# A change to a kernel

A Trainium2 kernel in raw Bass. Each change is traced through the code before it is run; then its result is given, and at the end why.

## The inputs

The reference program's inputs, by name, type and shape:

~~~text
L0_attn_seq: float32 [2, 1024, 128]
L0_attn_W_delta: float32 [128, 128]
L0_attn_b_delta: float32 [128]
L0_attn_W_value: float32 [128, 128]
L0_attn_b_value: float32 [128]
L0_ffn_weight: float32 [128, 128]
L0_ffn_alpha: float32 [1]
L0_ffn_bias: float32 [128]
L1_attn_W_Q: float32 [8, 128, 16]
L1_attn_W_K: float32 [8, 128, 16]
L1_attn_W_V: float32 [8, 128, 16]
L1_attn_W_G: float32 [128, 128]
L1_attn_W_O: float32 [128, 128]
L1_attn_gn_weight: float32 [128]
L1_attn_gn_bias: float32 [128]
L1_ffn_w_gate: float32 [128, 8]
L1_ffn_w_noise: float32 [128, 8]
L1_ffn_Wd: float32 [8, 128, 64]
L1_ffn_bd: float32 [8, 64]
L1_ffn_Wu: float32 [8, 64, 128]
L1_ffn_bu: float32 [8, 128]
~~~

## The kernel

This version passes the check below. Parts that the changes do not touch are left out, as marked.

~~~python
from contextlib import ExitStack
import numpy as np
import concourse.bass as bass
from concourse import mybir
F32 = mybir.dt.float32
ALU = mybir.AluOpType
ACT = mybir.ActivationFunctionType
AX = mybir.AxisListType
P = 128
BATCH, SEQ, DIM = 2, 1024, 128
PAIRS = SEQ // P
HEADS, HEAD = 8, 16
CHUNK = 64
CHUNKS = P // CHUNK
STRIPES = 4
EXPERTS, NECK = 8, 64
DOWN = EXPERTS * NECK // P
EPS = 1e-5
LAG = 3
PEEL = 3
W_PARTS = [("delta", DIM), ("value", DIM), ("ffn", DIM), ("b_delta", 1), ("b_value", 1), ("b_ffn", 1),
           ("alpha", 1)]
V_PARTS = [("qk", 2 * DIM), ("v", DIM), ("g_logit", DIM + EXPERTS), ("o", DIM),
           ("down", EXPERTS * NECK), ("up", DOWN * DIM), ("b_down", DOWN), ("b_up", DIM),
           ("gn_w", DIM), ("gn_b", DIM)]
C_PARTS = [("identity", P), ("causal", CHUNK), ("same_head", DIM), ("even_head", 1), ("odd_head", 1),
           ("descending", BATCH * EXPERTS)]
def columns(parts):
    at, out = 0, {}
    for name, n in parts:
        out[name] = (at, at + n)
        at += n
    return out, at
W_AT, W_N = columns(W_PARTS)
V_AT, V_N = columns(V_PARTS)
C_AT, C_N = columns(C_PARTS)
def constants():
# ... lines 38 to 40 left out
    put("identity", np.eye(P))
    put("causal", np.arange(CHUNK)[None, :] >= (r % CHUNK)[:, None])
    put("same_head", (r // HEAD)[:, None] == (np.arange(DIM) // HEAD)[None, :])
    put("even_head", (r // HEAD % 2 == 0)[:, None])
    put("odd_head", (r // HEAD % 2 == 1)[:, None])
    put("descending", np.tile(np.arange(EXPERTS, 0, -1), BATCH)[None, :])
# ... lines 47 to 56 left out
    both = np.stack([grow, 1.0 / grow], 1)
# ... lines 58 to 60 left out
def two_layers(nc, x, w0, w1, const, tables, gate_rows, out):
    with ExitStack() as ctx:
        def sb(name, *shape):
            return ctx.enter_context(nc.sbuf_tensor(name, [P, *shape], F32))
        def sem(name):
            return ctx.enter_context(nc.semaphore(name))
# ... lines 67 to 73 left out
        W = {k: w0_sb[:, a:b] for k, (a, b) in W_AT.items()}
        V = {k: w1_sb[:, a:b] for k, (a, b) in V_AT.items()}
        C = {k: c_sb[:, a:b] for k, (a, b) in C_AT.items()}
# ... lines 77 to 86 left out
        moments0 = sb("moments0", BATCH, 2)
        var0 = sb("var0", BATCH)
        rstd0 = sb("rstd0", BATCH)
# ... lines 90 to 104 left out
        xn1T = sb("xn1T", BATCH * P)
        xn1T_twice = sb("xn1T_twice", BATCH * CHUNKS, 2, CHUNK)
        by_cos = sb("by_cos", BATCH, 2 * DIM)
        by_sin = sb("by_sin", BATCH, 2 * DIM)
        qk = sb("qk", BATCH, 2, DIM)
        v_twice = sb("v_twice", BATCH, CHUNKS, DIM)
        v_split = sb("v_split", BATCH, CHUNKS, DIM)
        qT = sb("qT", BATCH * P)
        kT = sb("kT", BATCH, CHUNKS, 2, CHUNK)
        sig_g = sb("sig_g", BATCH, DIM)
        g_silu = sb("g_silu", BATCH, PAIRS, DIM)
# ... lines 116 to 130 left out
        gated_h = sb("gated_h", DOWN, BATCH * P)
        masked = sb("masked", STRIPES, BATCH, CHUNKS, CHUNK)
        state_a = sb("state_a", BATCH, DIM)
        state_b = sb("state_b", BATCH, DIM)
# ... lines 135 to 146 left out
        update = sb("update", BATCH, DIM)
        ps = ctx.enter_context(nc.psum_tensor("ps", [P, 8, 512], F32))
# ... lines 149 to 157 left out
        bank_s = ps[:, 7, 0:256]
        scores = ps[:, 3:7, 0:256]
        names = """x_first x_rest w0_in w1_in const_in tab_in ones_set zeros_set carry_set state_set v_split_set
            neg_half_set abs_sum_r abs_total threshold_m threshold_r above_r below_r tern_sign tern_r neg_b_r
# ... lines 162 to 165 left out
            first2_r hot2_r margin_r share1_r share2_r part1_r part2_r gates_r gates_T gatesT_r gate_rows_w
            gate_wide_in down_z0 down_z1 hidden_r0 hidden_r1 gated_h_r moe_z scores_z masked_r state_k0
            state_b_r state_k1 state_a_r y_z y_sum_r y_mid_r y_sq_r y_var_r y_vare_r y_rstd_r y_norm_r y_w_r y_b_r
            gated_y_r gated_y_T gated_yT_r ret_z sig_moe_r moe_silu_r update_r out_r out_w""".split()
        S = {n: sem(n) for n in names}
        def live(p):
            return not isinstance(p, int) or 0 <= p < PAIRS
        def first(p):
            return isinstance(p, int) and p == 0
        def at_least(p, n):
            return not isinstance(p, int) or p >= n
        def through(p):
            return min(p + 1, PAIRS) if isinstance(p, int) else p + 1
        def all_steps(engine, step):
            for s in range(-1, PEEL):
                step(s)
            with engine.Fori(PEEL + 2, PAIRS + 1) as count:
                step(count - 2)
            for s in range(PAIRS - 1, PAIRS + LAG):
                step(s)
        def pair(buffer, b, p):
            return buffer[:, b, p, :] if isinstance(p, int) else buffer[:, b, bass.ds(p, 1), :]
        def both(buffer, p):
            return buffer[:, :, p, :] if isinstance(p, int) else buffer[:, :, bass.ds(p, 1), :]
        block = ctx.enter_context(nc.Block())
        @block.sync
        def _(sp):
            x_in = x.rearrange("b (p t) d -> t b p d", t=P)
            sp.dma_start(x_sb[:, :, 0:1, :], x_in[:, :, 0:1, :]).then_inc(S["x_first"], 16)
            sp.dma_start(w0_sb[:], w0).then_inc(S["w0_in"], 16)
            sp.dma_start(x_sb[:, 0, 1:PAIRS, :], x_in[:, 0, 1:PAIRS, :]).then_inc(S["x_rest"], 16)
            sp.dma_start(x_sb[:, 1, 1:PAIRS, :], x_in[:, 1, 1:PAIRS, :]).then_inc(S["x_rest"], 16)
            sp.dma_start(w1_sb[:], w1).then_inc(S["w1_in"], 16)
            sp.dma_start(tab[:], tables).then_inc(S["tab_in"], 16)
            def spread_gates(p):
                sp.wait_ge(S["gatesT_r"], p + 1)
                if not first(p):
                    sp.wait_ge(S["gate_wide_in"], p * 32)
                sp.dma_start(gate_rows, gatesT[0:EXPERTS, :]).then_inc(S["gate_rows_w"], 16)
                sp.wait_ge(S["gate_rows_w"], p * 16 + 16)
                if not first(p):
                    sp.wait_ge(S["gated_h_r"], p)
                rows = gate_rows.rearrange("(c h) t -> h c t", h=2)
                for h in range(2):
                    src = rows[h].rearrange("(o c) t -> o c t", o=1).to_broadcast([NECK, DOWN, BATCH * P])
                    sp.dma_start(gate_wide[NECK * h:NECK * (h + 1)], src).then_inc(S["gate_wide_in"], 16)
            def store(p):
                sp.wait_ge(S["out_r"], p + 1)
                o = out.rearrange("b (p t) d -> t b p d", t=P)
                for b in range(BATCH):
                    if isinstance(p, int):
                        dst = o[:, b, p, :]
                    else:
                        dst = o[:, b, bass.ds(p, 1), :]
                    sp.dma_start(dst, pair(out_sb, b, p)).then_inc(S["out_w"], 16)
            def step(s):
                if live(s - 2):
                    spread_gates(s - 2)
                if live(s - 3):
                    store(s - 3)
            all_steps(sp, step)
            sp.wait_ge(S["out_w"], 16 * BATCH * PAIRS)
        @block.tensor
        def _(pe):
# ... lines 230 to 236 left out
            def turn_y(p):
                pe.wait_ge(S["gated_y_r"], p + 1)
                pe.wait_ge(S["moe_silu_r"], p + 1)
                for b in range(BATCH):
                    mm = pe.transpose(bank_t[:, half(b)], gated_y[:, b, :], C["identity"])
                mm.then_inc(S["gated_y_T"], 1)
            def turn_x(p):
                pe.wait_ge(S["xn0_r"], p + 1)
                if at_least(p, 2):
                    pe.wait_ge(S["xn1T_r"], p - 1)
                if at_least(p, 4):
                    pe.wait_ge(S["update_r"], p - 3)
                for b in range(BATCH):
                    mm = pe.transpose(bank_x[:, half(b)], xn0[:, b, :], C["identity"])
                mm.then_inc(S["xn0_T"], 1)
            def output(p):
                pe.wait_ge(S["gated_yT_r"], p + 1)
                for b in range(BATCH):
                    mm = pe.matmul(bank_t[:, half(b)], gated_yT[:, half(b)], V["o"], start=True, stop=True)
                mm.then_inc(S["ret_z"], 1)
            def project0(p):
                pe.wait_ge(S["xn0T_r"], p + 1)
                if first(p):
                    pe.wait_ge(S["w0_in"], 16)
                if not first(p):
                    pe.wait_ge(S["x1_r"], p)
                pe.matmul(bank_dv[:, 0:256], W["delta"], xn0T[:], start=True, stop=True)
                pe.matmul(bank_dv[:, 256:512], W["value"], xn0T[:], start=True, stop=True).then_inc(S["dv_z"], 1)
            def project_ffn(p):
                if first(p):
                    pe.wait_ge(S["tern_r"], 1)
                if at_least(p, 2):
                    pe.wait_ge(S["g_silu_r"], p - 1)
                    pe.wait_ge(S["logits_r"], p - 1)
                pe.matmul(bank_f[:, 0:256], w_tern[:], xn0T[:], start=True, stop=True).then_inc(S["ffn_z"], 1)
            def turn_gated0(p):
                pe.wait_ge(S["gated0_r"], p + 1)
                for b in range(BATCH):
                    mm = pe.transpose(bank_dv[:, half(b)], gated0[:, half(b)], C["identity"])
                mm.then_inc(S["gated0_T"], 1)
            def turn_x1(p):
                pe.wait_ge(S["xn1_r"], p + 1)
                pe.wait_ge(S["xn0T_r"], through(p + 1))
                if at_least(p, 3):
                    pe.wait_ge(S["update_r"], p - 2)
                for b in range(BATCH):
                    mm = pe.transpose(bank_t[:, half(b)], xn1[:, b, :], C["identity"])
                mm.then_inc(S["xn1_T"], 1)
            def project_qk(p):
                if first(p):
                    pe.wait_ge(S["w1_in"], 16)
                pe.wait_ge(S["xn1T_r"], p + 1)
                if not first(p):
                    pe.wait_ge(S["hidden_r1"], p)
                    pe.wait_ge(S["masked_r"], 2 * p)
                for b in range(BATCH):
                    mm = pe.matmul(bank_qk[:, b * 256:b * 256 + 256], xn1T[:, half(b)], V["qk"],
                                   start=True, stop=True)
                mm.then_inc(S["qk_z"], 1)
            def project_vg(p):
                pe.wait_ge(S["xn1T_twice_r"], p + 1)
                for b in range(BATCH):
                    for k in range(CHUNKS):
                        n = b * CHUNKS + k
                        mm = pe.matmul(bank_v[:, n * DIM:(n + 1) * DIM], xn1T_twice[:, n, :, :].rearrange("p h t -> p (h t)"),
                                       V["v"], start=True, stop=True)
                mm.then_inc(S["v_z"], 1)
                pe.wait_ge(S["ffn_silu_r"], through(p + 1))
                if not first(p):
                    pe.wait_ge(S["gatesT_r"], p)
                for b in range(BATCH):
                    mm = pe.matmul(g_logits[:, b, :], xn1T[:, half(b)], V["g_logit"], start=True, stop=True)
                mm.then_inc(S["g_z"], 1)
            def turn_qk(p):
                pe.wait_ge(S["qk_r"], p + 1)
                for i in range(2):
                    for b in range(BATCH):
                        mm = pe.transpose(bank_qkT[:, (2 * i + b) * P:(2 * i + b + 1) * P], qk[:, b, i, :],
                                          C["identity"])
                mm.then_inc(S["qk_T"], 1)
            def experts_down(p):
                for c in range(DOWN):
                    if c == 2:
                        pe.wait_ge(S["v_split_r"], p + 1)
                    bank = (bank_qk, bank_v)[c // 2]
                    mm = pe.matmul(bank[:, (c % 2) * 256:(c % 2) * 256 + 256], V["down"][:, c * P:(c + 1) * P],
                                   xn1T[:], start=True, stop=True)
                    if c % 2:
                        mm.then_inc(S[f"down_z{c // 2}"], 1)
            def turn_gates(p):
                pe.wait_ge(S["gates_r"], p + 1)
                pe.wait_ge(S["g_silu_r"], p + 1)
                pe.wait_ge(S["ffn_silu_r"], through(p + 2))
                for b in range(BATCH):
                    mm = pe.transpose(bank_f[0:EXPERTS, half(b)], gates[:, b, :], C["identity"])
                mm.then_inc(S["gates_T"], 1)
            def score(p, n):
                b, k = divmod(n, CHUNKS)
                if n == 0:
                    pe.wait_ge(S["qT_r"], p + 1)
                    pe.wait_ge(S["kT_r"], p + 1)
                    pe.wait_ge(S["hidden_r1"], p + 1)
                    if not first(p):
                        pe.wait_ge(S["y_mid_r"], p)
                for i in range(STRIPES):
                    rows = slice(32 * i, 32 * i + 32)
                    at = n * CHUNK
                    mm = pe.matmul(scores[:, i, at:at + CHUNK], kT[rows, b, k, :, :], qT[rows, at:at + CHUNK],
                                   start=True, stop=True, tile_position=(32 * i, 0))
                if n == BATCH * CHUNKS - 1:
                    mm.then_inc(S["scores_z"], 1)
            def add_to_state(p, k):
                rows = slice(64 * k, 64 * k + 64)
                if k == 0:
                    pe.wait_ge(S["v_twice_r"], p + 1)
                    if first(p):
                        pe.wait_ge(S["state_set"], 1)
                    else:
                        pe.wait_ge(S["state_a_r"], p)
                else:
                    pe.wait_ge(S["state_b_r"], p + 1)
                for b in range(BATCH):
                    mm = pe.matmul(bank_s[:, b * DIM:(b + 1) * DIM], qk[rows, b, 1, :], v_twice[rows, b, k, :],
                                   start=False, stop=False, skip_group_check=True, tile_position=(64 * k, 0))
                mm.then_inc(S[f"state_k{k}"], 1)
            def read_out(p, k):
                if k == 0:
                    pe.wait_ge(S["masked_r"], 2 * p + 2)
                    pe.wait_ge(S["v_split_r"], p + 1)
                rows = slice(64 * k, 64 * k + 64)
                state = (state_a, state_b)[k]
                for b in range(BATCH):
                    at = b * P + k * CHUNK
                    pe.matmul(bank_y[rows, b * DIM:(b + 1) * DIM], qT[:, at:at + CHUNK], state[:, b, :],
                              start=True, stop=False, skip_group_check=True)
                    for i in range(STRIPES):
                        mm = pe.matmul(bank_y[rows, b * DIM + 32 * i:b * DIM + 32 * i + 32],
                                       masked[:, i, b, k, :], v_split[:, b, k, 32 * i:32 * i + 32],
                                       start=False, stop=(i == STRIPES - 1), skip_group_check=True)
                if k == CHUNKS - 1:
                    mm.then_inc(S["y_z"], 1)
            def experts_up(p, b):
                if b == 0:
                    pe.wait_ge(S["gated_h_r"], p + 1)
                    pe.wait_ge(S["xn1T_r"], through(p + 2))
                    pe.wait_ge(S["xn0T_r"], through(p + 3))
                    if isinstance(p, int) and p > 0:
                        pe.wait_ge(S["update_r"], p)
                o = bank_x[:, half(b)]
                for c in range(DOWN):
                    pe.matmul(o, gated_h[:, c, half(b)], V["up"][:, c * DIM:(c + 1) * DIM],
                              start=(c == 0), stop=False)
                mm = pe.matmul(o, gatesT[0:EXPERTS, half(b)], V["b_up"][0:EXPERTS, :], start=False, stop=True)
                if b == BATCH - 1:
                    mm.then_inc(S["moe_z"], 1)
            def step(s):
                z, a, b, c, d = s + 1, s, s - 1, s - 2, s - 3
                if live(a):
                    project0(a)
                if live(c):
                    score(c, 0)
                if live(a):
                    project_ffn(a)
                if live(c):
                    score(c, 1)
                if live(d):
                    experts_up(d, 0)
                if live(c):
                    score(c, 2)
                if live(d):
                    experts_up(d, 1)
                if live(c):
                    score(c, 3)
                    turn_gates(c)
                if live(a):
                    turn_gated0(a)
                if live(c):
                    add_to_state(c, 0)
                if live(d):
                    turn_y(d)
                if live(c):
                    read_out(c, 0)
                if live(d):
                    output(d)
                if live(b):
                    project_qk(b)
                if live(c):
                    add_to_state(c, 1)
                    read_out(c, 1)
                if live(b):
                    project_vg(b)
                if live(z):
                    turn_x(z)
                if live(b):
                    turn_qk(b)
                    experts_down(b)
                if live(a):
                    turn_x1(a)
            all_steps(pe, step)
        @block.scalar
        def _(act):
            act.dma_start(c_sb[:], const).then_inc(S["const_in"], 16)
            def norm0_out(p):
                act.wait_ge(S["xn0_T"], p + 1)
                if not first(p):
                    act.wait_ge(S["ffn_z"], p)
                act.copy(xn0T[:], bank_x).then_inc(S["xn0T_r"], 1)
            def sigmoids0(p):
                if first(p):
                    act.wait_ge(S["w0_in"], 16)
                    act.wait_ge(S["neg_b_r"], 1)
                act.wait_ge(S["dv_z"], p + 1)
# ... lines 449 to 458 left out
            def norm1_out(p):
                act.wait_ge(S["xn1_T"], p + 1)
                if not first(p):
                    act.wait_ge(S["down_z1"], p)
                chunks = bank_t.rearrange("p (n o t) -> p n o t", o=1, t=CHUNK).to_broadcast([P, BATCH * CHUNKS, 2, CHUNK])
                act.copy(xn1T_twice[:], chunks).then_inc(S["xn1T_twice_r"], 1)
                act.copy(xn1T[:], bank_t).then_inc(S["xn1T_r"], 1)
            def v_out(p):
                act.wait_ge(S["v_z"], p + 1)
                if first(p):
                    act.wait_ge(S["v_split_set"], 1)
                else:
                    act.wait_ge(S["y_z"], p)
                act.copy(v_twice[:].rearrange("p b k d -> p (b k d)"), bank_v).then_inc(S["v_twice_r"], 1)
                for h in range(2):
                    rows = slice(64 * h, 64 * h + 64)
                    of_heads = lambda a: a.rearrange("p (s h d) -> p s h d", h=2, d=HEAD)[:, :, h, :]
                    ins = act.copy(of_heads(v_split[rows].rearrange("p b k d -> p (b k d)")), of_heads(bank_v[rows]))
                ins.then_inc(S["v_split_r"], 1)
            def gate_sigmoid(p):
                act.wait_ge(S["g_z"], p + 1)
                if not first(p):
                    act.wait_ge(S["g_silu_r"], p)
                act.activation(sig_g[:], g_logits[:, :, 0:DIM], ACT.Sigmoid).then_inc(S["sig_g_r"], 1)
            def shares(p):
                act.wait_ge(S["margin_r"], p + 1)
                if not first(p):
                    act.wait_ge(S["gates_r"], p)
                act.activation(share1[:], margin[:], ACT.Sigmoid).then_inc(S["share1_r"], 1)
                act.activation(share2[:], margin[:], ACT.Sigmoid, scale=-1.0).then_inc(S["share2_r"], 1)
            def qk_out(p):
                act.wait_ge(S["qk_T"], p + 1)
                if not first(p):
                    act.wait_ge(S["y_z"], p)
                act.copy(qT[:], bank_qkT[:, 0:256]).then_inc(S["qT_r"], 1)
                keys = bank_qkT[:, 256:512].rearrange("p (b k j) -> p (b k) j", b=BATCH, k=CHUNKS)
                spots = kT[:].rearrange("p b k h j -> p (b k) h j")
                act.activation(spots[:, :, 0, :], keys, ACT.Copy, scale=C["even_head"])
                act.activation(spots[:, :, 1, :], keys, ACT.Copy, scale=C["odd_head"]).then_inc(S["kT_r"], 1)
            def gates_out(p):
                act.wait_ge(S["gates_T"], p + 1)
                if not first(p):
                    act.wait_ge(S["moe_z"], p)
                    act.wait_ge(S["gate_rows_w"], p * 16)
                act.copy(gatesT[0:EXPERTS, :], bank_f[0:EXPERTS, 0:256]).then_inc(S["gatesT_r"], 1)
            def experts_relu(p):
                for c in range(DOWN):
                    if c % 2 == 0:
                        act.wait_ge(S[f"down_z{c // 2}"], p + 1)
                    if c == 0 and not first(p):
                        act.wait_ge(S["gated_h_r"], p)
                    bank = (bank_qk, bank_v)[c // 2]
                    ins = act.activation(hidden[:, c, :], bank[:, (c % 2) * 256:(c % 2) * 256 + 256], ACT.Relu,
                                         bias=V["b_down"][:, c:c + 1])
                    if c % 2:
                        ins.then_inc(S[f"hidden_r{c // 2}"], 1)
            def y_out(p):
                act.wait_ge(S["gated_y_T"], p + 1)
                act.wait_ge(S["moe_z"], p + 1)
                act.copy(gated_yT[:], bank_t).then_inc(S["gated_yT_r"], 1)
            def group_square(p):
                act.wait_ge(S["y_mid_r"], p + 1)
                if not first(p):
                    act.wait_ge(S["y_var_r"], p)
                act.activation(y_sq[:], y_mid[:], ACT.Square).then_inc(S["y_sq_r"], 1)
            def moe_sigmoid(p):
                act.wait_ge(S["moe_z"], p + 1)
                act.wait_ge(S["masked_r"], 2 * p + 2)
                act.activation(sig_moe[:], bank_x, ACT.Sigmoid, scale=0.5).then_inc(S["sig_moe_r"], 1)
            def step(s):
                z, a, b, c, d = s + 1, s, s - 1, s - 2, s - 3
                if live(b):
                    norm1_out(b)
                if live(a):
                    sigmoids0(a)
                if live(c):
                    shares(c)
                if live(d):
                    moe_sigmoid(d)
                if live(c):
                    gates_out(c)
                if live(d):
                    y_out(d)
                if live(b):
                    v_out(b)
                    gate_sigmoid(b)
                if live(z):
                    norm0_out(z)
                if live(c):
                    group_square(c)
                if live(b):
                    qk_out(b)
                    experts_relu(b)
            all_steps(act, step)
        @block.vector
        def _(dve):
            spread = lambda ap, n, m: ap.rearrange("p (n o) -> p n o", o=1).to_broadcast([P, n, m])
            dve.memset(ones[:], 1.0).then_inc(S["ones_set"], 1)
            dve.memset(carry[:], 0.0).then_inc(S["carry_set"], 1)
            dve.wait_ge(S["w0_in"], 16)
            dve.tensor_reduce(abs_sum[:], W["ffn"], AX.X, ALU.add, apply_absolute_value=True).then_inc(S["abs_sum_r"], 1)
            dve.tensor_scalar(neg_b_delta[:], W["b_delta"], -1.0, None, ALU.mult).then_inc(S["neg_b_r"], 1)
            dve.wait_ge(S["abs_total"], 1)
            dve.tensor_scalar(threshold[:, 0:1], bank_f[:, 0:1], 1.0 / (DIM * DIM), 0.7, ALU.mult, ALU.mult).then_inc(S["threshold_m"], 1)
            dve.wait_ge(S["threshold_m"], 1)
            dve.tensor_scalar(threshold[:, 1:2], threshold[:, 0:1], -1.0, None, ALU.mult).then_inc(S["threshold_r"], 1)
            dve.wait_ge(S["threshold_r"], 1)
            dve.tensor_scalar(above[:], W["ffn"], threshold[:, 0:1], None, ALU.is_gt).then_inc(S["above_r"], 1)
# ... lines 567 to 570 left out
            dve.wait_ge(S["tern_sign"], 1)
            dve.tensor_scalar(w_tern[:], above[:], W["alpha"], None, ALU.mult).then_inc(S["tern_r"], 1)
            def normalise(p, buffer, moments, rstd, xn, n):
                dve.wait_ge(S[f"rstd{n}_r"], p + 1)
                dve.wait_ge(S[f"moments{n}_r"], p + 1)
                for b in range(BATCH):
                    ins = dve.tensor_scalar(xn[:, b, :], pair(buffer, b, p), moments[:, b, 0:1], rstd[:, b:b + 1],
                                            ALU.subtract, ALU.mult)
                ins.then_inc(S[f"xn{n}_r"], 1)
            def norm0_stats(p, b):
                dve.wait_ge(S["x_first"], 16)
                if b == 0 and not first(p):
                    dve.wait_ge(S["x_rest"], 32)
                ins = dve.bn_stats(stats0[:, b, :], pair(x_sb, b, p))
                if b == BATCH - 1:
                    ins.then_inc(S["stats0_r"], 1)
            def norm0_moments(p):
                dve.wait_ge(S["x_first"], 16)
                dve.wait_ge(S["stats0_r"], p + 1)
                if not first(p):
                    dve.wait_ge(S["xn0_r"], p)
                for b in range(BATCH):
                    ins = dve.bn_aggr(moments0[:, b, :], stats0[:, b, :])
                ins.then_inc(S["moments0_r"], 1)
            def norm0(p):
                if not first(p):
                    dve.wait_ge(S["xn0_T"], p)
                normalise(p, x_sb, moments0, rstd0, xn0, 0)
            def driven(p):
                dve.wait_ge(S["delta_r"], p + 1)
                dve.wait_ge(S["keep_r"], p + 1)
                if not first(p):
                    dve.wait_ge(S["scan_r"], 2 * p)
                dve.scalar_tensor_tensor(drive[:], bank_dv[:, 256:512], W["b_value"], delta[:], ALU.add,
                                         ALU.mult).then_inc(S["drive_r"], 1)
            def recurrence(p, b):
                dve.wait_ge(S["drive_r"], p + 1)
                if first(p):
                    dve.wait_ge(S["carry_set"], 1)
                elif b == 0:
                    dve.wait_ge(S["carry_r"], p)
                    dve.wait_ge(S["gated0_r"], p)
                at = slice(b * P, (b + 1) * P)
                dve.tensor_tensor_scan(scan[:, b, :], keep[:, at], drive[:, at], carry[:, b:b + 1],
                                       ALU.mult, ALU.add).then_inc(S["scan_r"], 1)
            def silu0(p):
                dve.wait_ge(S["sig_ffn_r"], p + 1)
                if not first(p):
                    dve.wait_ge(S["gated0_r"], p)
                dve.scalar_tensor_tensor(ffn_silu[:], bank_f[:, 0:256], W["b_ffn"], sig_ffn[:], ALU.add,
                                         ALU.mult).then_inc(S["ffn_silu_r"], 1)
            def carry_over(p):
                dve.wait_ge(S["scan_r"], p * 2 + 2)
                dve.tensor_copy(carry[:], scan[:, :, P - 1]).then_inc(S["carry_r"], 1)
            def residual0(p):
                dve.wait_ge(S["gated0_T"], p + 1)
                dve.tensor_tensor(both(x1_sb, p), bank_dv[:, 0:256].rearrange("p (b d) -> p b d", b=BATCH), both(x_sb, p),
                                  ALU.add).then_inc(S["x1_r"], 1)
            def norm1_stats(p):
                dve.wait_ge(S["x_first"], 16)
                dve.wait_ge(S["x1_r"], p + 1)
                for b in range(BATCH):
                    ins = dve.bn_stats(stats1[:, b, :], pair(x1_sb, b, p))
                ins.then_inc(S["stats1_r"], 1)
            def norm1_moments(p):
                dve.wait_ge(S["x_first"], 16)
                dve.wait_ge(S["stats1_r"], p + 1)
                if not first(p):
                    dve.wait_ge(S["xn1_r"], p)
                for b in range(BATCH):
                    ins = dve.bn_aggr(moments1[:, b, :], stats1[:, b, :])
                ins.then_inc(S["moments1_r"], 1)
            def norm1(p):
                if not first(p):
                    dve.wait_ge(S["xn1_T"], p)
                normalise(p, x1_sb, moments1, rstd1, xn1, 1)
            def rotate(p):
                if first(p):
                    dve.wait_ge(S["tab_in"], 16)
                dve.wait_ge(S["qk_z"], p + 1)
                if not first(p):
                    dve.wait_ge(S["qk_r"], p)
                for i, dst in enumerate((by_cos, by_sin)):
                    t = tab[:, p, i, :] if isinstance(p, int) else tab[:, bass.ds(p, 1), i, :].rearrange("p o d -> p (o d)")
                    for b in range(BATCH):
                        ins = dve.tensor_tensor(dst[:, b, :].rearrange("p (c t) -> p c t", t=2),
                                                bank_qk[:, b * 256:b * 256 + 256].rearrange("p (c t) -> p c t", t=2),
                                                spread(t, DIM, 2), ALU.mult)
                    ins.then_inc(S[f"rot{i + 1}_r"], 1)
            def gate_silu(p):
                dve.wait_ge(S["sig_g_r"], p + 1)
                dve.tensor_tensor(both(g_silu, p), g_logits[:, :, 0:DIM], sig_g[:], ALU.mult).then_inc(S["g_silu_r"], 1)
            def logits_out(p):
                dve.wait_ge(S["sig_g_r"], p + 1)
                dve.tensor_copy(logits[:], g_logits[:, :, DIM:]).then_inc(S["logits_r"], 1)
            def largest(p, n):
                dve.wait_ge(S[("logits_r", "rest_r")[n - 1]], p + 1)
                values, top = ((logits, top1), (rest, top2))[n - 1]
                dve.tensor_reduce(top[:], values[:], AX.X, ALU.max).then_inc(S[f"top{n}_r"], 1)
            def where_largest(p, n):
                values, top = ((logits, top1), (rest, top2))[n - 1]
                dve.wait_ge(S[f"top{n}_r"], p + 1)
                dve.tensor_tensor(is_top[:], values[:], spread(top[:], BATCH, EXPERTS), ALU.is_equal).then_inc(S[f"istop{n}_r"], 1)
            def order_keys(p, n):
                dve.wait_ge(S[f"istop{n}_r"], p + 1)
                dve.tensor_tensor(is_top[:], is_top[:], C["descending"].rearrange("p (b e) -> p b e", b=BATCH),
                                  ALU.mult).then_inc(S[f"firstkey{n}_r"], 1)
            def first_key(p, n):
                dve.wait_ge(S[f"firstkey{n}_r"], p + 1)
                dve.tensor_reduce(first_at[:], is_top[:], AX.X, ALU.max).then_inc(S[f"first{n}_r"], 1)
            def one_hot(p, n):
                dve.wait_ge(S[f"first{n}_r"], p + 1)
                hot = (hot1, hot2)[n - 1]
                if n == 1 and not first(p):
                    dve.wait_ge(S["gates_r"], p)
                dve.tensor_tensor(hot[:], is_top[:], spread(first_at[:], BATCH, EXPERTS), ALU.is_equal).then_inc(S[f"hot{n}_r"], 1)
            def without_first(p):
                dve.wait_ge(S["hot1_r"], p + 1)
                dve.scalar_tensor_tensor(rest[:], hot1[:], -3.0e38, logits[:], ALU.mult, ALU.add).then_inc(S["rest_r"], 1)
            def lead(p):
                dve.wait_ge(S["top2_r"], p + 1)
                dve.tensor_tensor(margin[:], top1[:], top2[:], ALU.subtract).then_inc(S["margin_r"], 1)
            def weigh(p):
                dve.wait_ge(S["share1_r"], p + 1)
                dve.wait_ge(S["share2_r"], p + 1)
                dve.wait_ge(S["hot2_r"], p + 1)
                dve.tensor_tensor(hot1[:], hot1[:], spread(share1[:], BATCH, EXPERTS), ALU.mult).then_inc(S["part1_r"], 1)
                dve.tensor_tensor(hot2[:], hot2[:], spread(share2[:], BATCH, EXPERTS), ALU.mult).then_inc(S["part2_r"], 1)
                dve.wait_ge(S["part1_r"], p + 1)
                dve.wait_ge(S["part2_r"], p + 1)
                if not first(p):
                    dve.wait_ge(S["gates_T"], p)
                dve.tensor_tensor(gates[:], hot1[:], hot2[:], ALU.add).then_inc(S["gates_r"], 1)
            def gate_hidden(p):
                dve.wait_ge(S["hidden_r1"], p + 1)
                dve.wait_ge(S["gate_wide_in"], p * 32 + 32)
                if not first(p):
                    dve.wait_ge(S["moe_z"], p)
                dve.tensor_tensor(gated_h[:], hidden[:], gate_wide[:], ALU.mult).then_inc(S["gated_h_r"], 1)
            def mask_scores(p):
                if first(p):
                    dve.wait_ge(S["const_in"], 16)
                dve.wait_ge(S["scores_z"], p + 1)
                if not first(p):
                    dve.wait_ge(S["y_z"], p)
                causal = C["causal"].rearrange("p (o i) -> p o i", o=1).to_broadcast([P, BATCH * CHUNKS, CHUNK])
                for h in range(2):
                    for i in (2 * h, 2 * h + 1):
                        ins = dve.tensor_tensor(masked[:, i].rearrange("p b k i -> p (b k) i"),
                                                scores[:, i, :].rearrange("p (n i) -> p n i", i=CHUNK), causal, ALU.mult)
                    ins.then_inc(S["masked_r"], 1)
            def state_out(p, k):
                dve.wait_ge(S[f"state_k{k}"], p + 1)
                dst, done = ((state_b, "state_b_r"), (state_a, "state_a_r"))[k]
                if k == 0 and not first(p):
                    dve.wait_ge(S["y_z"], p)
                same = C["same_head"].rearrange("p (o d) -> p o d", o=1).to_broadcast([P, BATCH, DIM])
                dve.tensor_tensor(dst[:], bank_s.rearrange("p (b d) -> p b d", b=BATCH), same, ALU.mult).then_inc(S[done], 1)
            def group_centre(p):
                dve.wait_ge(S["y_z"], p + 1)
                y = bank_y.rearrange("p (g d) -> p g d", d=HEAD)
                if not first(p):
                    dve.wait_ge(S["y_norm_r"], p)
                    dve.wait_ge(S["y_sq_r"], p)
                dve.tensor_reduce(y_sum[:], y, AX.X, ALU.add).then_inc(S["y_sum_r"], 1)
                dve.wait_ge(S["y_sum_r"], p + 1)
                dve.scalar_tensor_tensor(y_mid[:], spread(y_sum[:], BATCH * HEADS, HEAD), -1.0 / HEAD, y, ALU.mult,
                                         ALU.add).then_inc(S["y_mid_r"], 1)
            def group_variance(p):
                dve.wait_ge(S["y_sq_r"], p + 1)
                if not first(p):
                    dve.wait_ge(S["y_vare_r"], p)
                dve.tensor_reduce(y_var[:], y_sq[:], AX.X, ALU.add).then_inc(S["y_var_r"], 1)
            def group_norm(p):
                dve.wait_ge(S["y_rstd_r"], p + 1)
                dve.wait_ge(S["y_mid_r"], p + 1)
                dve.tensor_tensor(y_norm[:], y_mid[:], spread(y_rstd[:], BATCH * HEADS, HEAD), ALU.mult).then_inc(S["y_norm_r"], 1)
            def moe_out(p):
                dve.wait_ge(S["sig_moe_r"], p + 1)
                dve.wait_ge(S["y_rstd_r"], p + 1)
                dve.scalar_tensor_tensor(moe_silu[:], bank_x, 0.5, sig_moe[:], ALU.mult,
                                         ALU.mult).then_inc(S["moe_silu_r"], 1)
            def combine(p):
                dve.wait_ge(S["ret_z"], p + 1)
                dve.wait_ge(S["moe_silu_r"], p + 1)
                dve.wait_ge(S["y_rstd_r"], p + 1)
                dve.tensor_tensor(update[:].rearrange("p b d -> p (b d)"), bank_t, moe_silu[:],
                                  ALU.mult).then_inc(S["update_r"], 1)
            def step(s):
                z, a, b, c, d = s + 1, s, s - 1, s - 2, s - 3
                if live(c):
                    largest(c, 1)
                if live(z):
                    norm0_stats(z, 0)
                if live(c):
                    where_largest(c, 1)
                if live(z):
                    norm0_stats(z, 1)
                if live(c):
                    order_keys(c, 1)
                if live(d):
                    group_norm(d)
                if live(c):
                    first_key(c, 1)
                if live(z):
                    norm0_moments(z)
                if live(c):
                    one_hot(c, 1)
                if live(a):
                    driven(a)
                if live(c):
                    without_first(c)
                if live(a):
                    recurrence(a, 0)
                if live(c):
                    largest(c, 2)
                if live(a):
                    recurrence(a, 1)
                if live(c):
                    where_largest(c, 2)
                    lead(c)
                if live(a):
                    silu0(a)
                if live(c):
                    order_keys(c, 2)
                if live(a):
                    carry_over(a)
                if live(c):
                    first_key(c, 2)
                if live(z):
                    norm0(z)
                if live(c):
                    one_hot(c, 2)
                    weigh(c)
                if live(d):
                    moe_out(d)
                if live(c):
                    mask_scores(c)
                if live(a):
                    residual0(a)
                    norm1_stats(a)
                if live(c):
                    state_out(c, 0)
                if live(a):
                    norm1_moments(a)
                if live(d):
                    combine(d)
                if live(b):
                    rotate(b)
                if live(a):
                    norm1(a)
                if live(c):
                    state_out(c, 1)
                    group_centre(c)
                    gate_hidden(c)
                if live(b):
                    gate_silu(b)
                    logits_out(b)
                if live(c):
                    group_variance(c)
            all_steps(dve, step)
        @block.gpsimd
        def _(pool):
            pool.memset(zeros[:], 0.0).then_inc(S["zeros_set"], 1)
            pool.memset(state_a[:], 0.0).then_inc(S["state_set"], 1)
            pool.memset(v_split[:], 0.0).then_inc(S["v_split_set"], 1)
            pool.memset(neg_half[:], -0.5).then_inc(S["neg_half_set"], 1)
            def inverse_root(p, moments, var, rstd, n):
                pool.wait_ge(S["neg_half_set"], 1)
                pool.wait_ge(S[f"moments{n}_r"], p + 1)
                pool.tensor_scalar(var[:], moments[:, :, 1], EPS, 1.0, ALU.add, ALU.mult).then_inc(S[f"var{n}_r"], 1)
                pool.wait_ge(S[f"var{n}_r"], p + 1)
                if not first(p):
                    pool.wait_ge(S[f"xn{n}_r"], p)
                pool.tensor_tensor(rstd[:], var[:], neg_half[:, 0:BATCH], ALU.pow).then_inc(S[f"rstd{n}_r"], 1)
            def gate0(p):
                pool.wait_ge(S["scan_r"], p * 2 + 2)
                pool.wait_ge(S["ffn_silu_r"], p + 1)
                if not first(p):
                    pool.wait_ge(S["gated0_T"], p)
                pool.tensor_tensor(gated0[:], scan[:].rearrange("p b t -> p (b t)"), ffn_silu[:], ALU.mult).then_inc(S["gated0_r"], 1)
            def rotate(p):
                pool.wait_ge(S["rot2_r"], p + 1)
                if not first(p):
                    pool.wait_ge(S["y_z"], p)
                o = qk[:].rearrange("p b i (c t) -> p (b i c) t", t=2)
                c = by_cos[:].rearrange("p b (c t) -> p (b c) t", t=2)
                n = by_sin[:].rearrange("p b (c t) -> p (b c) t", t=2)
                pool.tensor_tensor(o[:, :, 0], c[:, :, 0], n[:, :, 1], ALU.subtract)
                pool.tensor_tensor(o[:, :, 1], c[:, :, 1], n[:, :, 0], ALU.add).then_inc(S["qk_r"], 1)
            def group_root(p):
                pool.wait_ge(S["neg_half_set"], 1)
                pool.wait_ge(S["y_var_r"], p + 1)
                pool.tensor_scalar(y_vare[:], y_var[:], 1.0 / HEAD, EPS, ALU.mult, ALU.add).then_inc(S["y_vare_r"], 1)
                pool.wait_ge(S["y_vare_r"], p + 1)
                if not first(p):
                    pool.wait_ge(S["y_norm_r"], p)
                pool.tensor_tensor(y_rstd[:], y_vare[:], neg_half[:], ALU.pow).then_inc(S["y_rstd_r"], 1)
            def group_out(p):
                if first(p):
                    pool.wait_ge(S["w1_in"], 16)
                wide = lambda a: a.rearrange("p (o d) -> p o d", o=1).to_broadcast([P, BATCH, DIM])
                pool.wait_ge(S["y_norm_r"], p + 1)
                pool.tensor_tensor(y_w[:], y_norm[:].rearrange("p (b h) d -> p b (h d)", b=BATCH), wide(V["gn_w"]),
                                   ALU.mult).then_inc(S["y_w_r"], 1)
                pool.wait_ge(S["y_w_r"], p + 1)
                pool.tensor_tensor(y_w[:], y_w[:], wide(V["gn_b"]), ALU.add).then_inc(S["y_b_r"], 1)
                pool.wait_ge(S["y_b_r"], p + 1)
                pool.wait_ge(S["g_silu_r"], p + 1)
                pool.wait_ge(S["y_mid_r"], p + 1)
                pool.tensor_tensor(gated_y[:], y_w[:], both(g_silu, p), ALU.mult).then_inc(S["gated_y_r"], 1)
            def residual1(p):
                pool.wait_ge(S["update_r"], p + 1)
                pool.tensor_tensor(both(out_sb, p), update[:], both(x1_sb, p), ALU.add).then_inc(S["out_r"], 1)
            def step(s):
                z, a, b, c, d = s + 1, s, s - 1, s - 2, s - 3
                if live(d):
                    group_out(d)
                if live(z):
                    inverse_root(z, moments0, var0, rstd0, 0)
                if live(a):
                    gate0(a)
                    inverse_root(a, moments1, var1, rstd1, 1)
                if live(d):
                    residual1(d)
                if live(b):
                    rotate(b)
                if live(c):
                    group_root(c)
            all_steps(pool, step)
def kernel(L0_attn_seq, L0_attn_W_delta, L0_attn_b_delta, L0_attn_W_value, L0_attn_b_value, L0_ffn_weight,
           L0_ffn_alpha, L0_ffn_bias, L1_attn_W_Q, L1_attn_W_K, L1_attn_W_V, L1_attn_W_G, L1_attn_W_O,
           L1_attn_gn_weight, L1_attn_gn_bias, L1_ffn_w_gate, L1_ffn_w_noise, L1_ffn_Wd, L1_ffn_bd, L1_ffn_Wu,
           L1_ffn_bu):
    import concourse.bacc as bacc
    from concourse.bass_utils import run_bass_kernel_spmd
    heads = lambda w: np.asarray(w).transpose(1, 0, 2).reshape(DIM, DIM)
    rows = lambda v: np.broadcast_to(np.asarray(v)[None, :], (P, len(v)))
    bu = np.zeros((P, DIM), np.float32)
    bu[:EXPERTS] = L1_ffn_bu
    w0 = np.concatenate([
        np.asarray(L0_attn_W_delta).T, np.asarray(L0_attn_W_value).T, np.asarray(L0_ffn_weight).T,
        np.asarray(L0_attn_b_delta)[:, None], np.asarray(L0_attn_b_value)[:, None],
        np.asarray(L0_ffn_bias)[:, None], rows(L0_ffn_alpha)], axis=1)
    w1 = np.concatenate([
        heads(L1_attn_W_Q), heads(L1_attn_W_K), heads(L1_attn_W_V), L1_attn_W_G, L1_ffn_w_gate, L1_attn_W_O,
        np.asarray(L1_ffn_Wd).transpose(1, 0, 2).reshape(DIM, EXPERTS * NECK),
        np.asarray(L1_ffn_Wu).reshape(DOWN, P, DIM).transpose(1, 0, 2).reshape(P, DOWN * DIM),
        np.asarray(L1_ffn_bd).reshape(DOWN, P).T, bu, rows(L1_attn_gn_weight), rows(L1_attn_gn_bias)], axis=1)
    const, tables = constants()
# ... lines 921 to 923 left out
    args = [nc.dram_tensor(k, v.shape, F32, kind="ExternalInput").ap() for k, v in arrays.items()]
    gate_rows = nc.dram_tensor("gate_rows", (EXPERTS, BATCH * P), F32, kind="Internal").ap()
    out = nc.dram_tensor("out", (BATCH, SEQ, DIM), F32, kind="ExternalOutput").ap()
# ... lines 927 to 930 left out
~~~

## The check

Each version is built for the chip and then run in the instruction-level simulator with its race detector on. The run must end, and the outputs must be finite and agree with the reference within bounds. A version can fail by a data race, a semaphore race, a deadlock, NaN or inf, wrong values, a read of memory that it has not written, or a refusal by the build. The simulator fills memory that was never written with NaN and refuses most reads of bytes that still belong to an earlier tile.

## Change 1, to the kernel above

~~~diff
--- before.py
+++ after.py
@@ -288,7 +288,7 @@
                 pe.wait_ge(S["xn1T_r"], p + 1)
                 if not first(p):
                     pe.wait_ge(S["hidden_r1"], p)
-                    pe.wait_ge(S["masked_r"], 2 * p)
+                    pe.wait_ge(S["masked_r"], CHUNKS * p)
                 for b in range(BATCH):
                     mm = pe.matmul(bank_qk[:, b * 256:b * 256 + 256], xn1T[:, half(b)], V["qk"],
                                    start=True, stop=True)
@@ -361,7 +361,7 @@
                 mm.then_inc(S[f"state_k{k}"], 1)
             def read_out(p, k):
                 if k == 0:
-                    pe.wait_ge(S["masked_r"], 2 * p + 2)
+                    pe.wait_ge(S["masked_r"], CHUNKS * (p + 1))
                     pe.wait_ge(S["v_split_r"], p + 1)
                 rows = slice(64 * k, 64 * k + 64)
                 state = (state_a, state_b)[k]
@@ -407,7 +407,6 @@
                     experts_up(d, 1)
                 if live(c):
                     score(c, 3)
-                    turn_gates(c)
                 if live(a):
                     turn_gated0(a)
                 if live(c):
@@ -415,13 +414,15 @@
                 if live(d):
                     turn_y(d)
                 if live(c):
+                    turn_gates(c)
                     read_out(c, 0)
+                if live(b):
+                    project_qk(b)
+                if live(c):
+                    add_to_state(c, 1)
                 if live(d):
                     output(d)
-                if live(b):
-                    project_qk(b)
-                if live(c):
-                    add_to_state(c, 1)
+                if live(c):
                     read_out(c, 1)
                 if live(b):
                     project_vg(b)
@@ -523,7 +524,7 @@
                 act.activation(y_sq[:], y_mid[:], ACT.Square).then_inc(S["y_sq_r"], 1)
             def moe_sigmoid(p):
                 act.wait_ge(S["moe_z"], p + 1)
-                act.wait_ge(S["masked_r"], 2 * p + 2)
+                act.wait_ge(S["masked_r"], CHUNKS * (p + 1))
                 act.activation(sig_moe[:], bank_x, ACT.Sigmoid, scale=0.5).then_inc(S["sig_moe_r"], 1)
             def step(s):
                 z, a, b, c, d = s + 1, s, s - 1, s - 2, s - 3
@@ -535,10 +536,9 @@
                     shares(c)
                 if live(d):
                     moe_sigmoid(d)
+                    y_out(d)
                 if live(c):
                     gates_out(c)
-                if live(d):
-                    y_out(d)
                 if live(b):
                     v_out(b)
                     gate_sigmoid(b)
@@ -713,12 +713,10 @@
                 dve.wait_ge(S["scores_z"], p + 1)
                 if not first(p):
                     dve.wait_ge(S["y_z"], p)
-                causal = C["causal"].rearrange("p (o i) -> p o i", o=1).to_broadcast([P, BATCH * CHUNKS, CHUNK])
-                for h in range(2):
-                    for i in (2 * h, 2 * h + 1):
-                        ins = dve.tensor_tensor(masked[:, i].rearrange("p b k i -> p (b k) i"),
-                                                scores[:, i, :].rearrange("p (n i) -> p n i", i=CHUNK), causal, ALU.mult)
-                    ins.then_inc(S["masked_r"], 1)
+                causal = C["causal"].rearrange("p (o n i) -> p o n i", o=1, n=1).to_broadcast([P, STRIPES, BATCH, CHUNK])
+                for k in range(CHUNKS):
+                    at_chunk = scores.rearrange("p s (b k i) -> p s b k i", b=BATCH, i=CHUNK)[:, :, :, k, :]
+                    dve.tensor_tensor(masked[:, :, :, k, :], at_chunk, causal, ALU.mult).then_inc(S["masked_r"], 1)
             def state_out(p, k):
                 dve.wait_ge(S[f"state_k{k}"], p + 1)
                 dst, done = ((state_b, "state_b_r"), (state_a, "state_a_r"))[k]
@@ -768,40 +766,36 @@
                     norm0_stats(z, 1)
                 if live(c):
                     order_keys(c, 1)
+                if live(z):
+                    norm0_moments(z)
+                if live(c):
+                    first_key(c, 1)
+                    one_hot(c, 1)
+                    without_first(c)
+                    largest(c, 2)
+                    where_largest(c, 2)
+                    lead(c)
+                if live(a):
+                    driven(a)
+                if live(c):
+                    order_keys(c, 2)
+                if live(a):
+                    recurrence(a, 0)
+                if live(c):
+                    first_key(c, 2)
+                if live(a):
+                    recurrence(a, 1)
+                if live(c):
+                    one_hot(c, 2)
+                if live(a):
+                    silu0(a)
+                    carry_over(a)
                 if live(d):
                     group_norm(d)
                 if live(c):
-                    first_key(c, 1)
-                if live(z):
-                    norm0_moments(z)
-                if live(c):
-                    one_hot(c, 1)
-                if live(a):
-                    driven(a)
-                if live(c):
-                    without_first(c)
-                if live(a):
-                    recurrence(a, 0)
-                if live(c):
-                    largest(c, 2)
-                if live(a):
-                    recurrence(a, 1)
-                if live(c):
-                    where_largest(c, 2)
-                    lead(c)
-                if live(a):
-                    silu0(a)
-                if live(c):
-                    order_keys(c, 2)
-                if live(a):
-                    carry_over(a)
-                if live(c):
-                    first_key(c, 2)
+                    weigh(c)
                 if live(z):
                     norm0(z)
-                if live(c):
-                    one_hot(c, 2)
-                    weigh(c)
                 if live(d):
                     moe_out(d)
                 if live(c):
@@ -813,21 +807,21 @@
                     state_out(c, 0)
                 if live(a):
                     norm1_moments(a)
+                if live(b):
+                    rotate(b)
                 if live(d):
                     combine(d)
-                if live(b):
-                    rotate(b)
+                if live(c):
+                    state_out(c, 1)
                 if live(a):
                     norm1(a)
                 if live(c):
-                    state_out(c, 1)
                     group_centre(c)
                     gate_hidden(c)
+                    group_variance(c)
                 if live(b):
                     gate_silu(b)
                     logits_out(b)
-                if live(c):
-                    group_variance(c)
             all_steps(dve, step)
         @block.gpsimd
         def _(pool):
@@ -884,17 +878,18 @@
                 pool.tensor_tensor(both(out_sb, p), update[:], both(x1_sb, p), ALU.add).then_inc(S["out_r"], 1)
             def step(s):
                 z, a, b, c, d = s + 1, s, s - 1, s - 2, s - 3
+                if live(z):
+                    inverse_root(z, moments0, var0, rstd0, 0)
+                if live(a):
+                    gate0(a)
                 if live(d):
                     group_out(d)
-                if live(z):
-                    inverse_root(z, moments0, var0, rstd0, 0)
-                if live(a):
-                    gate0(a)
+                if live(a):
                     inverse_root(a, moments1, var1, rstd1, 1)
+                if live(b):
+                    rotate(b)
                 if live(d):
                     residual1(d)
-                if live(b):
-                    rotate(b)
                 if live(c):
                     group_root(c)
             all_steps(pool, step)
~~~

### Trace

1. The hunks, in order.
 - project_qk, read_out and moe_sigmoid: the `masked_r` thresholds become `CHUNKS * p` and `CHUNKS * (p + 1)`.
 - PE step: turn_gates(c) moves after turn_y(d). project_qk(b) and add_to_state(c,1) move ahead of output(d). Touches bank_f, bank_t, bank_qk, bank_s.
 - ACT step: y_out(d) goes before gates_out(c).
 - mask_scores: four instructions by stripe become two by chunk, over `scores` (banks 3 to 6) and `masked`.
 - DVE step: the top-two chain is packed together, group_norm(d) and norm0(z) move later, rotate(b) goes before combine(d), state_out(c,1) before norm1(a), and group_variance(c) before gate_silu(b).
 - Pool step: inverse_root(z) and gate0(a) go before group_out(d), and rotate(b) before residual1(d).

2. Counts of `masked_r`. `CHUNKS` is 2, so thresholds stay 2p and 2p+2. `for k in range(CHUNKS)` increments once per instruction, two per pair: after pair 0 it is 2, after pair 3 it is 8, after pair 7 it is 16. Each consumer waits for both increments, so none uses a half-written mask.

3. New mask operand. `scores` is [128,4,256]; splitting 256 as b=2, k=2, i=64 and fixing k gives [128,4,2,64], steps 512, 128, 1. `masked[:, :, :, k, :]` is [128,4,2,64], steps 256, 128, 1. score puts chunk n = b*2+k at column n*64, so (b,k) agree on both sides. `causal` broadcasts 64 columns over stripes and batches, as needed. For k=0 and 1 the writes cover every byte of `masked`. There are three free dims; the Trainium skill's page on DVE operands and state gives this instruction three 3-D patterns. One input is PSUM and one SBUF, fp32, on VectorE, and the advanced-details page allows one instruction to read several PSUM banks. Shape and legality hold.

4. Does the mask read collide with PE in banks 3 to 6? All score matmuls precede `scores_z`. read_out(c,0) waits for `masked_r` at 2c+2, and project_qk(b) for 2b, the same number since b=c+1. PE is in order after those waits. No PE write to those banks comes between scores_z and the last mask.

5. PE order and bank_t/bank_x. The exact slices are in left-out lines, so sharing one bank is taken as the worst case. The chain for d: experts_up, `moe_z`; moe_sigmoid, `sig_moe_r`; moe_out, `moe_silu_r`; turn_y waits for that, `gated_y_T`; y_out, `gated_yT_r`; output waits, `ret_z`; combine, `update_r`. turn_x(z) then waits `update_r` at p-3: for z=4 it waits for 1, that is d=0. Every hand-over is a wait on the previous user, so placing project_qk between turn_y and output opens nothing.

6. bank_f after moving turn_gates. It waits `gates_r`, `g_silu_r` at c+1 and `ffn_silu_r` through a. project_vg(b) writes g_logits only after `gatesT_r` at b, which is gates_out(c). At s=3 (a=3,b=2,c=1) it needs gatesT_r 2, and gates_out(1) gives it. At s=9, with a=9, through(c+2) is capped at 8, which silu0(7) reached. Ordered.

7. The state. read_out(c,0) reads state_a; state_out(c,1) overwrites it after `state_k1`, incremented by add_to_state(c,1), still after read_out(c,0) on PE. read_out(c,1) reads state_b with no wait of its own, but add_to_state(c,1) before it waits `state_b_r` at c+1. Next pair's state_out(k=0) waits `y_z`. v_twice and qk are rewritten after `y_z`, which follows both add_to_state calls. Those waits suffice.

8. Can the new PE/ACT order lock? y_out(d) now precedes gates_out(c). y_out needs turn_y(d), which needs moe_out(d) and group_out(d). turn_y no longer stands behind turn_gates. DVE reaches moe_out after weigh(c), which needs shares(c), earlier than moe_sigmoid on ACT. group_out(d) needs group_norm(d), before weigh on DVE, and Pool's gate0(a), which needs scan and silu0(a), both before group_norm. sigmoids0's body is partly left out; its position relative to shares is unchanged. turn_gates(c) then gets `gates_r` from weigh. No cycle.

9. DVE rotate(b) before combine(d). rotate needs `qk_z`, hence project_qk(b), hence turn_gates(c) and read_out(c,0), whose waits are met by weigh and mask_scores, earlier on DVE. project_qk no longer stands behind output, and add_to_state(c,1) needs state_out(c,0), earlier on DVE. combine then needs output(d), which needs y_out(d). state_out(c,1) needs `state_k1`, before output on PE. norm1(a) needs Pool's inverse_root(a), whose predecessors gate0 and group_out are free by step 8.

10. group_variance(c) before gate_silu(b): does ACT need gate_silu(b) first? group_square(c) stands behind v_out(b), gate_sigmoid(b) and norm0_out(z). gate_sigmoid waits `g_silu_r` at p, the previous pair. norm0_out needs turn_x(z), behind project_vg(b), which needs `gatesT_r` of c; turn_x needs update_r of d, from combine. gate_hidden(c) ahead of it needs gate_wide from sync, fed by gates_out(c). None needs gate_silu(b). At s=7 (c=5, b=6) the same holds; at s=10 only d=7 is live. No cycle.

11. Pool. rotate(b) before residual1(d): rotate needs rot2_r(b) and y_z of c, from read_out(c,1) behind output(d); neither needs residual1. Reuse of `update`: combine(d) waits y_rstd_r(d), from group_root one step earlier, still after residual1(d-1) on Pool. The cores are not mutually barred, but each runs its instructions in turn, so completion of the later one on all cores covers the earlier. Similarly gated_y is rewritten after `y_mid_r` of d, implying `y_z`, hence turn_y(d-1). y_norm is rewritten after y_rstd_r(d), which follows group_out(d-1).

12. The packed top-two chain. With spacer instructions gone, reads of a just-written vector depend on waits, since the VectorE page says drain does not make same-engine read-after-write safe. The waits run top1_r, istop1_r, firstkey1_r, first1_r, hot1_r, rest_r, top2_r, istop2_r, firstkey2_r, first2_r, hot2_r, each before its consumer. is_top is reused only after top2_r, which follows hot1_r; lead waits top2_r. top1 and margin are rewritten after the previous weigh waited for the shares. norm0 still waits rstd0_r and moments0_r. Covered.

13. Riskiest is the three-free-dim mask over four banks, closed by `scores_z` before it, `masked_r` after it and the 3-D patterns of step 3. Next is the crossed ACT/PE order, closed by the chain of step 8. No fault found; the forecast is that the version passes, with the residue in the left-out bank slices and sigmoids0.

Verdict before the run: it passes the check (chance of passing: 87 in 100).

### Result

The version passed the check.

## Why change 1 passed

A near version failed with a data race:

~~~text
PsumBankConflict: PSUM bank conflict (core 0): PE WRITE(ps) and the earlier DVE READ(ps) both use PSUM bank 6, partitions 0-31, and nothing orders them: the earlier instruction is DVE instruction #86 and engine PE is only synchronized with DVE instructions through #85.
Prior Instruction I-1229 : DVE TensorTensor out=[dt.float32@masked_set+64:[[1024, 128], [128, 8], [1, 64]]] in=[dt.float32@ps_set+1600:[[4096, 128], [512, 4], [128, 2], [1, 64]], dt.float32@c_sb_set+128:[[338, 128], [0, 4], [0, 2], [1, 64]]] op=AluOpType.mult  update:S[masked_r]++1
[cut]
~~~

From that version to this one:

~~~diff
--- before.py
+++ after.py
@@ -361,6 +361,6 @@
                 mm.then_inc(S[f"state_k{k}"], 1)
             def read_out(p, k):
-                pe.wait_ge(S["masked_r"], CHUNKS * p + k + 1)
                 if k == 0:
+                    pe.wait_ge(S["masked_r"], CHUNKS * (p + 1))
                     pe.wait_ge(S["v_split_r"], p + 1)
                 rows = slice(64 * k, 64 * k + 64)
~~~

The riskiest place is the split of `mask_scores` by chunk. Each of its two instructions reads all four score banks, 3 to 6, because `scores` is `ps[:, 3:7, 0:256]`. A mask for chunk 0 alone therefore leaves all four banks still to be read.

The near version let `read_out(p, 0)` go at `CHUNKS * p + k + 1`, that is 2p+1, after one increment. Its message names DVE #86 as the unordered read. The offset `ps_set+1600` is 3*512+64, so this is the k=1 mask. PE was synchronized only through #85, which fits the k=0 mask.

The PE instruction is cut. Likely it is the first `bank_y` matmul of `read_out(p, 0)`. The place of `bank_y` is left out, but `score` waits for `y_mid_r` before rewriting the score banks. `project_qk(b)` holds its own wait at 2b = 2c+2.

In this version `pe.wait_ge(S["masked_r"], CHUNKS * (p + 1))` at k == 0 demands 2p+2, so both reads end before PE writes. The old kernel waited for the same 2p+2.

The deciding rule is in the message and in the Trainium skill's PSUM page: two engines on one bank and quadrant must be ordered, even at different columns. A chip run of either version is not run.

The trace in hindsight. The forecast was right. Step 4 decided it: after `scores_z`, PE does not write banks 3 to 6 until `masked_r` reaches 2c+2; step 2 recounts the two increments per pair correctly.



Step 4's "No PE write to those banks comes between scores_z and the last mask" also covers `turn_gated0(a)`, `turn_y`, `turn_gates` and `add_to_state(c, 0)`. `bank_s` is in bank 7, but the slices of `bank_dv`, `bank_t` and `bank_f` are left out. Step 5 takes a shared `bank_t`/`bank_x` as a worst case, and step 8 leans on the partly hidden `sigmoids0`.

The pass settles, for the simulator, the doubts over those slices, the crossed ACT and PE order and the four-bank operand.

To carry over. When a mask over PSUM is regrouped so that each instruction spans several banks, check that PE's next write into any of those banks waits for the last of the reads, and not merely for the part of the mask whose data it uses.
